# A change to a kernel

A Trainium2 kernel in raw Bass. Each change is traced through the code before it is run; then its result is given, and at the end why.

## The inputs

From the reference program:

~~~python
kernel_name = 'mk_seq_postln_d2_jaxref_r8_6c1e16'
~~~

The reference program's inputs, by name, type and shape:

~~~text
L0_attn_x: float32 [4, 512, 512]
L0_attn_A_log: float32 [512, 16]
L0_attn_D: float32 [512]
L0_attn_x_proj_w: float32 [48, 512]
L0_attn_dt_proj_w: float32 [512, 16]
L0_attn_dt_proj_b: float32 [512]
L0_ffn_router_w: float32 [512, 16]
L0_ffn_router_b: float32 [16]
L0_ffn_router_bias: float32 [16]
L0_ffn_ew1: float32 [16, 512, 128]
L0_ffn_eb1: float32 [16, 128]
L0_ffn_ew2: float32 [16, 512, 128]
L0_ffn_eb2: float32 [16, 128]
L0_ffn_ew3: float32 [16, 128, 512]
L0_ffn_eb3: float32 [16, 512]
L0_ffn_sw1: float32 [512, 256]
L0_ffn_sb1: float32 [256]
L0_ffn_sw2: float32 [512, 256]
L0_ffn_sb2: float32 [256]
L0_ffn_sw3: float32 [256, 512]
L0_ffn_sb3: float32 [512]
L1_attn_w_q: float32 [512, 512]
L1_attn_w_k: float32 [512, 512]
L1_attn_w_v: float32 [512, 512]
L1_attn_w_o: float32 [512, 512]
L1_ffn_w1: float32 [1792, 512]
L1_ffn_w1_scale: float32 [14, 4]
L1_ffn_w3: float32 [1792, 512]
L1_ffn_w3_scale: float32 [14, 4]
L1_ffn_w2: float32 [512, 1792]
L1_ffn_w2_scale: float32 [4, 14]
~~~

## The kernel

This version passes the check below. Parts that the changes do not touch are left out, as marked.

~~~python
from contextlib import ExitStack
import numpy as np
# ... lines 3 to 8 stand in the diff
AX = mybir.AxisListType
P = 128
BATCH, SEQ, DIM = 4, 512, 512
TOK = BATCH * SEQ
KC = DIM // P
TILES = TOK // P
NB = 512
BLOCKS = TOK // NB
PER_BLOCK = NB // P
STATE, RANK = 16, 16
EXPERTS, GROUPS, INTER = 16, 4, 128
MLPS = EXPERTS + 2
TOP = 2
SORTED = TOP * TILES + EXPERTS - 1
WUP = 2 * KC * INTER
WN = WUP + DIM
HEADS, DK = 32, 16
# ... lines 26 to 36 left out
        self.eng, self.sem, self.base, self.n = eng, sem, 0, 0
# ... lines 38 to 48 left out
def clear(nc, sems):
    numbers = sorted(s.num for s in sems)
    with nc.Block() as block:
        @block.gpsimd
        def _(pool):
            first = numbers[0]
            for n, after in zip(numbers, numbers[1:] + [None]):
                if after != n + 1:
                    pool.sem_clear(range(first, n + 1))
                    first = after
def scoped(nc, ctx, tag, reused=False, side=None):
# ... lines 60 to 62 left out
    def sb(name, shape, dt=F32):
        return ctx.enter_context(nc.sbuf_tensor(f"{tag}_{name}", shape, dt, side=side))
    def ps(name, shape):
        return ctx.enter_context(nc.psum_tensor(f"{tag}_{name}", shape, F32))
    def sem(name):
        sems.append(ctx.enter_context(nc.semaphore(f"{tag}_{name}")))
        return sems[-1]
# ... lines 70 to 75 left out
        sb, _, sem = scoped(nc, ctx, tag)
        self.raw = sb("raw", [P, KC * DIM])
# ... lines 78 to 91 left out
def ssm(nc, a, g):
    with ExitStack() as ctx:
        sb, ps, sem = scoped(nc, ctx, "ssm", reused=True)
        GAP = 32
        ROWS = 2 * GAP + STATE
        AT_B, AT_C = slice(GAP, GAP + STATE), slice(2 * GAP, 2 * GAP + STATE)
        AT_LO, BOTH = slice(3 * GAP, 3 * GAP + STATE), slice(2 * GAP, 4 * GAP)
        RING = 4
        STEPS = BATCH * STATE
        LAST = KC - 1
# ... lines 102 to 111 left out
        zero = sb("zero", [P, DIM])
# ... lines 113 to 118 left out
        pos = g.X[:, 2 * KC:4 * KC, :].rearrange("p (s c) t -> p s c t", s=2)
# ... lines 120 to 125 left out
        da = ps("da", [P, 2, NB])
        cbc = ps("cbc", [P, NB])
        aux = ps("aux", [P, NB])
# ... lines 129 to 135 stand in the diff
        pos0_ready, rest0_ready, low0_ready, part0_ready = sem("pos0_ready"), sem("rest0_ready"), sem("low0_ready"), sem("part0_ready")
        dt0_ready, u0_ready = sem("dt0_ready"), sem("u0_ready")
        dbx00_ready = sem("dbx00_ready")
        b_in, c_in = [sem(f"b_in{k}") for k in range(RING)], [sem(f"c_in{k}") for k in range(RING)]
        dbx0_ready, dbx_ready, h_ready, hc_ready, hp_ready = sem("dbx0_ready"), sem("dbx_ready"), sem("h_ready"), sem("hc_ready"), sem("hp_ready")
        y_own, y_pool, y_read = sem("y_own"), sem("y_pool"), sem("y_read")
        da_ready, c_ready, skip_ready = sem("da_ready"), sem("c_ready"), sem("skip_ready")
        block = ctx.enter_context(nc.Block())
# ... lines 144 to 148 left out
        def _(sp):
            sp.dma_start(g.XT[:, :, 0:NB], a["xT"].rearrange("(c p) t -> p c t", p=P)[:, :, 0:NB]).then_inc(x_in[0], 16)
# ... lines 151 to 161 left out
            def store_rows(b):
                sp.wait_ge(rows_copied, b + 1)
                sp.dma_start(g.brow_dram[:, b, :], rows[AT_B, b % 2, :]).then_inc(stored[b % 2], 16)
                sp.dma_start(g.crow_dram[:, b, :], rows[AT_C, b % 2, :]).then_inc(stored[b % 2], 16)
            store_rows(0)
            for n in range(STEPS):
                b, m = n // STATE, n % STATE
                if m == 0:
                    sp.wait_ge(stored[b % 2], 32 * (b // 2 + 1))
# ... lines 171 to 176 left out
                    sp.wait_ge(hp_ready, n - RING + 1)
                sp.dma_start(cbs[:, n % RING, :], g.crow_dram[m, b].partition_broadcast(P)).then_inc(c_in[n % RING], 16)
                if n == 1:
# ... lines 180 to 190 stand in the diff
            nc.gpsimd.memset(zero[:], 0.0).then_inc(zeroed, 1)
            nc.gpsimd.memset(sel[:].bitcast(F32), 0.0).then_inc(consts, 1)
            nc.gpsimd.memset(c_parts[:].bitcast(F32), 0.0).then_inc(consts, 1)
            nc.gpsimd.memset(g.ident[:], 0.0).then_inc(consts, 1)
            pool.wait_ge(consts, 3)
            nc.gpsimd.affine_select(out=g.ident[:], in_=g.ident[:], compare_op=ALU.not_equal, fill=1.0, base=0,
                                    pattern=[[-1, P]], channel_multiplier=1).then_inc(consts, 1)
            pool.wait_ge(consts, 4)
            nc.gpsimd.affine_select(out=sel[AT_C], in_=sel[AT_C].bitcast(F32), compare_op=ALU.not_equal, fill=1.0, base=0,
                                    pattern=[[-1, STATE], [0, P]], channel_multiplier=1).then_inc(consts, 1)
            pool.wait_ge(consts, 5)
            nc.gpsimd.affine_select(out=sel[AT_LO], in_=sel[AT_LO].bitcast(F32), compare_op=ALU.not_equal, fill=1.0, base=0,
                                    pattern=[[-1, STATE], [0, P]], channel_multiplier=1).then_inc(consts, 1)
            pool.wait_ge(consts, 6)
            def scaled_x(b, c):
                pool.wait_ge(dt_ready, made(b, c))
                pool.wait_ge(x_in[b], 16)
# ... lines 208 to 245 left out
        def _(act):
# ... lines 247 to 282 left out
            def positive(b, c):
# ... lines 284 to 288 left out
                nc.scalar.activation(pos[:, b % 2, c, :], z_of(b, c), ACT.Relu,
                                     bias=dtb[:, c:c + 1]).then_inc(pos_ready if b else pos0_ready, 1)
# ... lines 291 to 340 left out
            for i in range(STEPS * KC):
# ... lines 342 to 351 left out
                nc.scalar.activation(da[:, i % 2, :], dt[:, b % 2, c, :], ACT.Exp,
                                     scale=minus_a[:, c, n % STATE:n % STATE + 1]).then_inc(da_ready, 1)
# ... lines 354 to 383 left out
        def _(dve):
# ... lines 385 to 420 left out
            def weigh(n, c):
                k = by_dve(n) + c
                dve.wait_ge(h_ready, KC * n + c + 1)
                dve.wait_ge(c_ready, n + 1)
                if k >= 2:
                    dve.wait_ge(y_own, k - 1)
                nc.vector.tensor_tensor(hc[:, k % 2, :], cbc[:], h[:, n % 2, c, :], ALU.mult).then_inc(hc_ready, 1)
# ... lines 428 to 470 left out
        def _(pe):
# ... lines 472 to 519 left out
            def gather(n, c):
                b, m = n // STATE, n % STATE
                if m == 0:
                    if b:
                        pe.wait_ge(y_read, KC * (b - 1) + c + 1)
                    else:
                        pe.wait_ge(mag_ready, KC + c + 1)
                        pe.wait_ge(pos_ready, made(1, c))
                if c == LAST:
                    pe.wait_ge(hp_ready, n + 1)
                    pe.matmul(y[:, c, :], g.ident[:], hp[:, n % 2, :], start=(m == 0),
                              stop=(m == STATE - 1)).then_inc(y_pool, 1)
                else:
                    k = by_dve(n) + c
                    pe.wait_ge(hc_ready, k + 1)
                    pe.matmul(y[:, c, :], g.ident[:], hc[:, k % 2, :], start=(m == 0),
                              stop=(m == STATE - 1)).then_inc(y_own, 1)
# ... lines 537 to 570 left out
def normalise_and_score(nc, a, g):
    with ExitStack() as ctx:
        sb, ps, sem = scoped(nc, ctx, "ln1", reused=True)
        RING, LAG = 4, 2
# ... lines 575 to 587 left out
        turned, x_ready, x_turned, hi_ready, lo_ready = (sem("turned"), sem("x_ready"), sem("x_turned"), sem("hi_ready"),
# ... lines 589 to 595 left out
        block = ctx.enter_context(nc.Block())
        @block.sync
        def _(sp):
            sp.dma_start(router[:], a["router_w"].rearrange("(c p) e -> p c e", p=P)).then_inc(router_in, 16)
            for dst, name in ((g.router_b, "router_b"), (g.router_bias, "router_bias"), (g.order, "order")):
                sp.dma_start(dst[:], a[name].partition_broadcast(P)).then_inc(g.router_in, 16)
            for s in range(2):
                sp.dma_start(g.raw[s][:], a["w123"][EXPERTS + s]).then_inc(g.shared_in[s], 16)
# ... lines 604 to 609 stand in the diff
        @block.gpsimd
        def _(pool):
            pool.memset(b3[:], 0.0).then_inc(b3_zero, 1)
# ... lines 613 to 615 left out
            pool.tensor_tensor(both[:, :, EXPERTS:PAIR], router[:], both[:, :, 0:EXPERTS].bitcast(F32),
                               ALU.subtract).then_inc(router_lo, 1)
            pool.memset(g.gate[:, EXPERTS:MLPS, :], 1.0).then_inc(gate_set, 1)
            pool.memset(g.gate[:, MLPS:PAIR, :], 0.0).then_inc(gate_set, 1)
            for s in range(2):
                pool.wait_ge(g.shared_in[s], 16)
                pool.tensor_scalar(g.wh[s][:], g.raw[s][:, 0:WN], 1.0, 0.0, ALU.mult, ALU.add).then_inc(g.shared_hi, 1)
                pool.wait_ge(g.shared_hi, s + 1)
                pool.tensor_tensor(g.wl[s][:], g.raw[s][:, 0:WN], g.wh[s][:].bitcast(F32),
                                   ALU.subtract).then_inc(g.shared_lo, 1)
# ... lines 626 to 723 left out
        def _(act):
            def high_part(m):
                act.wait_ge(x_turned, m + 1)
                nc.scalar.activation(g.XH[:, :, m * P:(m + 1) * P], pt[m % 2][:], ACT.Copy).then_inc(hi_ready, 1)
            def deviation(t):
                act.wait_ge(var_ready, t + 1)
                nc.scalar.activation(std[:, t:t + 1], mv[:, t, 1:2], ACT.Sqrt, bias=eps[:, 0:1]).then_inc(std_ready, 1)
            def copy_scores(b):
# ... lines 732 to 734 left out
                src = plT if b < BLOCKS - 1 else pr[0]
                nc.scalar.activation(lgT[b % 2][:], src[0:PAIR, :], ACT.Copy).then_inc(copied_T, 1)
            act.wait_ge(eps_ready, 1)
            nc.scalar.activation(unused[:], eps[:], ACT.Sqrt)
            for t in range(TILES + LAG):
                if t >= LAG:
                    high_part(t - LAG)
                if t < TILES:
                    deviation(t)
                if t >= 2 * PER_BLOCK and t % PER_BLOCK == 1:
# ... lines 745 to 761 stand in the diff
        rb = g.router_b
        rbias, order = g.router_bias, g.order
        taken = 0
        def spare(shape):
            nonlocal taken
            n = int(np.prod(shape[1:]))
            flat = g.sums[0:shape[0], taken:taken + n]
            taken += n
            names = [f"a{k}" for k in range(len(shape) - 1)]
            return flat.rearrange(f"p ({' '.join(names)}) -> p {' '.join(names)}", **dict(zip(names, shape[1:])))
# ... lines 772 to 775 left out
        gm, gm2, geq, gkey, g1, g2, keep, low = (spare(grouped) for _ in
                                                 ("gm", "gm2", "geq", "gkey", "g1", "g2", "keep", "low"))
        one, two, three_ = (sb(n, [P, TILES]) for n in ("one", "two", "three"))
        gT = sb("gT", [3 * PAIR, TOK], F32R)
        upper, ones = sb("upper", [P, P]), sb("ones", [P, P])
        steps, before, tile_no = spare([P, TILES]), spare([P, EXPERTS, EXPERTS]), spare([P, SORTED])
        held, start, end = (sb(n, [P, EXPERTS]) for n in ("held", "start", "end"))
        by_expert = [P, EXPERTS, TILES]
        inner, until, at_row = spare(by_expert), spare(by_expert), spare(by_expert)
        over, early = spare([P, EXPERTS, TILES]), spare([P, EXPERTS, EXPERTS])
# ... lines 786 to 791 stand in the diff
        hl = sb("hl", [P, 2, NB], F32R)
# ... lines 793 to 808 stand in the diff
        def _(sp):
            sp.dma_start(inner[:], a["inner"].partition_broadcast(P)).then_inc(loaded, 16)
# ... lines 811 to 822 stand in the diff
            nc.gpsimd.memset(ones[:], 1.0).then_inc(consts, 1)
# ... lines 824 to 845 stand in the diff
                                   g.XL[:, c, cols], c == 0, c == KC - 1)
                    mm.then_inc(ready, 1)
            def down(q):
                e = q // BLOCKS
                pe.wait_ge(hl_ready, q + 1)
                for j in range(PER_BLOCK):
# ... lines 852 to 857 stand in the diff
                        t = PER_BLOCK * q + j
                        pe.matmul(py[j][:], gT[:, t * P:(t + 1) * P], g.b3[:], start=True, stop=False)
                    three(pe, py[j][:], hh[:, q % 2, cols], hl[:, q % 2, cols], g.wh[e][:, WUP:], g.wl[e][:, WUP:],
                          e == 1, True).then_inc(y_ready, 1)
            def turn_gates(b):
                for j in range(PER_BLOCK):
                    t = b * PER_BLOCK + j
# ... lines 865 to 877 stand in the diff
            pe.wait_ge(placed, 1)
            turn_gates(2)
# ... lines 880 to 891 left out
        def _(act):
            def weigh(q):
                act.wait_ge(g_ready, q + 1)
                if q >= 2:
                    act.wait_ge(h_ready, q - 1)
                nc.scalar.activation(silu[:, q % 2, :], pg[q % 2][:], ACT.Silu,
                                     bias=g.raw[q // BLOCKS][:, WN:WN + 1]).then_inc(s_ready, 1)
            def high_part(q):
                act.wait_ge(h_ready, q + 1)
                if q >= 2:
                    act.wait_ge(y_ready, PER_BLOCK * (q - 1))
                nc.scalar.activation(hh[:, q % 2, :], h[:, q % 2, :], ACT.Copy).then_inc(hh_ready, 1)
            def gates(n, b):
                act.wait_ge(turned, n + 1)
# ... lines 906 to 916 stand in the diff
            weigh(3)
            gates(3, 2)
            for q in range(2, STEPS):
# ... lines 920 to 925 stand in the diff
            def hidden(q):
                dve.wait_ge(u_ready, q + 1)
# ... lines 928 to 930 left out
                nc.vector.scalar_tensor_tensor(out=h[:, q % 2, :], in0=pu[q % 2][:], scalar=g.raw[q // BLOCKS][:, WN + 1:WN + 2],
                                               in1=silu[:, q % 2, :], op0=ALU.add, op1=ALU.mult).then_inc(h_ready, 1)
            def low_part(q):
                dve.wait_ge(hh_ready, q + 1)
                nc.vector.tensor_tensor(hl[:, q % 2, :], h[:, q % 2, :], hh[:, q % 2, :].bitcast(F32),
                                        ALU.subtract).then_inc(hl_ready, 1)
            def gate_low(n, b):
                cols = slice(b * NB, (b + 1) * NB)
                dve.wait_ge(gate_hi, 2 * (n + 1))
                nc.vector.tensor_tensor(gT[2 * PAIR:3 * PAIR, cols], py[b][0:PAIR, :], gT[0:PAIR, cols].bitcast(F32),
                                        ALU.subtract).then_inc(gate_ready, 1)
            def along(x, n):
                return x.unsqueeze(2).to_broadcast([P, TILES, n])
            def do(ins):
                own.step(ins)
                own.settle()
# ... lines 947 to 998 left out
            do(nc.vector.tensor_reduce(held[:], over[:], AX.X, ALU.add))
            do(nc.vector.tensor_tensor(early[:], before[:], held[:].unsqueeze(1).to_broadcast([P, EXPERTS, EXPERTS]),
                                       ALU.mult))
            do(nc.vector.tensor_reduce(start[:], early[:], AX.X, ALU.add))
            do(nc.vector.tensor_tensor(end[:], start[:], held[:], ALU.add))
            do(nc.vector.tensor_scalar(start[:], start[:], float(P), None, ALU.mult))
            do(nc.vector.tensor_tensor(place[:], at_row[:].rearrange("p e t -> p t e"), start[:].unsqueeze(1).to_broadcast(full), ALU.add))
            for k, e in enumerate((e1, e2)):
                do(nc.vector.tensor_tensor(chosen[:], e[:], place[:], ALU.mult))
# ... lines 1008 to 1013 stand in the diff
                    dve.wait_ge(y_ready, PER_BLOCK * q + j + 1)
                    if q >= BLOCKS:
                        dve.wait_ge(y_added, PER_BLOCK * (q - BLOCKS) + j + 1)
                    base = g.X if q < BLOCKS else g.Y
                    nc.vector.tensor_tensor(g.Y[:, t, :], py[j][:], base[:, t, :], ALU.add).then_inc(y_added, 1)
# ... lines 1019 to 1022 left out
            do(nc.vector.tensor_tensor(past[:], end[0:1].unsqueeze(1).to_broadcast([1, SORTED, EXPERTS]),
                                       tile_no[0:1].unsqueeze(2).to_broadcast([1, SORTED, EXPERTS]), ALU.is_le))
            do(nc.vector.tensor_reduce(owner[:], past[:], AX.X, ALU.add))
            nc.vector.tensor_scalar(g.owner[:], owner[:], EXPERTS - 1.0, None, ALU.min).then_inc(owned, 1)
# ... lines 1027 to 1032 stand in the diff
            add(STEPS - 1)
def sorted_experts(nc, a, g):
    with ExitStack() as ctx:
        sb, ps, sem = scoped(nc, ctx, "exp", reused=True)
        YS = 4
        GU = 2 * INTER
        g.late_raw = sb("raw", [P, WN + 2])[:]
        raw = raw_slots(g)
        x = g.early_x + [sb(f"x{k}", [P, DIM]) for k in range(EARLY_X, XS)]
# ... lines 1042 to 1049 left out
        py = [ps(f"py{k}", [P, DIM]) for k in range(2)]
        x_in, w_in = g.x_in, g.w_in
        y_stored = [sem(f"y_stored{k}") for k in range(YS)]
        x_turned, xh_ready, xl_ready = sem("x_turned"), sem("xh_ready"), sem("xl_ready")
        up_hi, up_lo = sem("up_hi"), sem("up_lo")
        gu_ready, gu_copied, gu_turned = sem("gu_ready"), sem("gu_copied"), sem("gu_turned")
        s_ready, h_ready = sem("s_ready"), sem("h_ready")
        y_ready, y_copied = sem("y_ready"), sem("y_copied")
        block = ctx.enter_context(nc.Block())
        def arrived(eng, sems, j):
            eng.wait_ge(sems[j % len(sems)], 16 * (j // len(sems) + 1))
        def steps(stages):
            for n in range(SORTED + max(lag for lag, _ in stages)):
                for lag, do in stages:
                    if 0 <= n - lag < SORTED:
                        do(n - lag)
        @block.sync
        def _(sp):
            def load_w(j):
                if j >= RAWS:
# ... lines 1070 to 1091 stand in the diff
        def _(pool):
            def up_weights_hi(j):
                arrived(pool, w_in, j)
                if j >= 2:
# ... lines 1096 to 1102 stand in the diff
                arrived(pe, x_in, j)
                if j >= 2:
                    pe.wait_ge(xl_ready, j - 1)
                for c in range(KC):
                    mm = pe.transpose(pt[j % 2][:, c, :], x[j % XS][:, c * P:(c + 1) * P], g.ident[:])
                mm.then_inc(x_turned, 1)
# ... lines 1109 to 1134 left out
        def _(act):
# ... lines 1136 to 1140 left out
            def gate(j):
# ... lines 1142 to 1144 left out
                nc.scalar.activation(silu[j % 2][:], pr[j % 2][:, 0:INTER], ACT.Silu,
                                     bias=raw[j % RAWS][:, WN:WN + 1]).then_inc(s_ready, 1)
# ... lines 1147 to 1174 left out
SET = 4
PAIRS = SET // 2
ROWS = P // 2
QTILES = NB // P
TERMS = 3 * DK
def load_terms(queue, g, slot, w, which, done):
    unit, half = w // 2, w % 2
    for r, part in enumerate(((0, 0, 1), (0, 1, 0))[which]):
        src = g.qk_dram[which, part, unit, half * SET * DK:(half + 1) * SET * DK, :]
        for k in range(2):
            at = k * ROWS + r * DK
            queue.dma_start(slot[at:at + DK, :, :].bitcast(F32),
                            src.rearrange("(h k d) t -> k d h t", k=2, d=DK)[k]).then_inc(done, 16)
def load_select(queue, g, slot, done):
    for k in range(2):
        at = k * ROWS + TERMS
# ... lines 1191 to 1193 left out
def load_row_maxima(queue, g, slot, w, done):
    src = g.max_dram[w % 2].rearrange("(t r) q -> r t q", r=2 * SET)
    for k in range(2):
        at = k * ROWS + TERMS
# ... lines 1198 to 1200 left out
class FirstSets:
    LOADED = 3
    STEPS = 2 * QTILES
    def __init__(self, nc, ctx):
        sb, _, sem = scoped(nc, ctx, "early", side="right")
# ... lines 1206 to 1215 left out
        self.stored, self.v_stored = ([sem(f"{n}{k}") for k in range(2)] for n in ("stored", "v_stored"))
def normalise_and_project(nc, a, g):
    with ExitStack() as ctx:
        sb, ps, sem = scoped(nc, ctx, "proj")
        f = g.first
        LAG, GRING = 2, len(g.gathered)
# ... lines 1222 to 1225 left out
        std = sb("std", [P, TILES])
        rstd = sb("rstd", [P, TILES])
        eps = sb("eps", [P, 1])
        unused = sb("unused", [P, 1])
        rows = [t[:].bitcast(F32) for k in range(2) for t in (f.qs[k], f.ks[k])]
        minus = f.minus
        raw = [g.X[:, KC * k:KC * (k + 1), :] for k in (3, 1, 2)]
        wh = [sb(f"wh{k}", [P, KC, DIM], F32R) for k in range(3)]
        wl = [[t[:, k % PAIRS, :] for t in (f.qs[2], f.ks[2]) for k in range(PAIRS)]]
        for k in (Q, K):
            low = sb(f"wl{k}", [P, KC, DIM], F32R)
            wl.append([low[:, c, :] for c in range(KC)])
        hi, lo = f.hi, f.lo
# ... lines 1239 to 1241 left out
        p_first = [ps(f"first{k}", [P, NB]) for k in range(2)]
# ... lines 1243 to 1245 left out
        w_hi, v_lo, w_lo, pads, product = sem("w_hi"), sem("v_lo"), sem("w_lo"), sem("pads"), sem("product")
        added, stats_ready, var_ready, std_ready = sem("added"), sem("stats_ready"), sem("var_ready"), sem("std_ready")
        eps_ready, rstd_ready, x_ready, x_turned = sem("eps_ready"), sem("rstd_ready"), sem("x_ready"), sem("x_turned")
        xh_ready, xl_ready = sem("xh_ready"), sem("xl_ready")
        hi_ready, lo_ready, v_ready = sem("hi_ready"), sem("lo_ready"), sem("v_ready")
        stored, v_stored = f.stored, f.v_stored
# ... lines 1252 to 1306 left out
        block = ctx.enter_context(nc.Block())
# ... lines 1308 to 1351 left out
        def _(pool):
            def gather(t):
                if t >= GRING:
                    pool.wait_ge(added, TOP * (t - GRING + 1))
                for k in range(TOP):
                    nc.gpsimd.indirect_dma_start(rows[t % GRING][:, k, :], None, g.sorted_y,
                                                 bass.IndirectOffsetOnAxis(g.at[:, k, t:t + 1], 0)
                                                 ).then_inc(g.gathered[t % GRING], 16)
# ... lines 1360 to 1369 left out
        def _(pe):
# ... lines 1371 to 1380 left out
            def unit(u):
                kind, b, i = units[u]
# ... lines 1383 to 1406 left out
            def first(p):
# ... lines 1408 to 1413 left out
                for k in range(2):
                    at = slice(k * ROWS, k * ROWS + TERMS)
# ... lines 1416 to 1426 left out
        def _(act):
# ... lines 1428 to 1439 left out
            def unit(u):
                kind = units[u][0]
# ... lines 1442 to 1478 left out
        def _(dve):
            nc.vector.memset(eps[:], EPS).then_inc(eps_ready, 1)
            def v_weights_lo(c):
                dve.wait_ge(w_hi, c + 1)
                nc.vector.tensor_tensor(wl[V][c], raw[V][:, c, :], wh[V][:, c, :].bitcast(F32),
                                        ALU.subtract).then_inc(v_lo, 1)
            def weights_lo(k, c):
                dve.wait_ge(w_hi, KC * k + c + 1)
                nc.vector.tensor_tensor(wl[k][c], raw[k][:, c, :], wh[k][:, c, :].bitcast(F32),
                                        ALU.subtract).then_inc(w_lo, 1)
            def add_row(t, k):
                if k == 0:
                    dve.wait_ge(g.gathered[t % GRING], 16 * TOP * (t // GRING + 1))
                else:
                    dve.wait_ge(added, TOP * t + k)
# ... lines 1494 to 1496 left out
            def inverse_std(m):
                dve.wait_ge(std_ready, m + 1)
                nc.vector.reciprocal(rstd[:, m:m + 1], std[:, m:m + 1]).then_inc(rstd_ready, 1)
            def centre(m):
                dve.wait_ge(rstd_ready, m + 1)
                if KC <= m < 3 * KC:
                    dve.wait_ge(w_lo, KC * (m // KC))
                elif m >= 3 * KC:
                    dve.wait_ge(v_lo, KC)
                nc.vector.tensor_scalar(g.X[:, m, :], g.Y[:, m, :], mv[:, m, 0:1], rstd[:, m:m + 1], ALU.subtract,
                                        ALU.mult).then_inc(x_ready, 1)
            def stats_of(t):
                dve.wait_ge(added, TOP * (t + 1))
                nc.vector.bn_stats(stats[:, t, :], g.Y[:, t, :]).then_inc(stats_ready, 1)
            def low_part(m):
                dve.wait_ge(xh_ready, m + 1)
                cols = slice(m * P, (m + 1) * P)
                nc.vector.tensor_tensor(g.XL[:, :, cols], pt[m % 2][:], g.XH[:, :, cols].bitcast(F32),
                                        ALU.subtract).then_inc(xl_ready, 1)
# ... lines 1516 to 1563 left out
def attend(nc, a, g):
    with ExitStack() as ctx:
        sb, ps, sem = scoped(nc, ctx, "att")
        f = g.first
        SETS = BATCH * HEADS // SET
        RING = 5
# ... lines 1570 to 1572 left out
        USED = TERMS + 2 * SET
# ... lines 1574 to 1595 left out
        block = ctx.enter_context(nc.Block())
# ... lines 1597 to 1677 left out
        def _(pe):
# ... lines 1679 to 1688 left out
            def first(step, item):
# ... lines 1690 to 1697 left out
                at = slice(k * ROWS, k * ROWS + TERMS)
# ... lines 1699 to 1705 left out
            def second(step, pair):
# ... lines 1707 to 1715 left out
                for k in range(2):
                    at = slice(k * ROWS, k * ROWS + USED)
# ... lines 1718 to 1721 left out
            def weigh(step):
                s, kt = step // STEPS, step % STEPS
                if kt == 0:
                    pe.wait_ge(v_in[s % RING], 16 * (s // RING + 1))
                    if s:
                        pe.wait_ge(o_copied, s)
                pe.wait_ge(exp_done, 2 * step + 2)
                for j in range(SET):
                    mm = pe.matmul(p_out[VPAD * j:VPAD * (j + 1), :], v[s % RING][:, kt, VPAD * j:VPAD * (j + 1)],
                                   prob[step % 2][:, j, :], start=(kt == 0), stop=(kt == STEPS - 1))
                mm.then_inc(pv_done, 1)
# ... lines 1733 to 1764 left out
        def _(act):
            def exps(step, pair):
# ... lines 1767 to 1770 left out
                nc.scalar.activation(prob[step % 2][:, js, :], p_second[second_place(step, pair) % 2][:], ACT.Exp,
                                     scale=DK ** -0.5).then_inc(exp_done, 1)
# ... lines 1773 to 1795 left out
        def _(dve):
# ... lines 1797 to 1814 left out
            def divide(s):
# ... lines 1816 to 1825 left out
                tile, at = s // per * PER_BLOCK, s % per * SET * DK
# ... lines 1827 to 1841 left out
class PairWeights:
    PAIR = 2 * P
    W13 = KC * 2 * PAIR
    WN = W13 + 2 * DIM
    PIECE = 512
# ... lines 1847 to 1849 left out
        sb, _, sem = scoped(nc, ctx, "pairs")
        self.a = a
        self.scales = sb("scales", [P, FPAIRS, self.WN // P])
        self.raw = sb("raw", [P, self.WN])
# ... lines 1854 to 1875 left out
        at = slice(k * self.PIECE, (k + 1) * self.PIECE)
# ... lines 1877 to 1901 left out
def output_and_mlp(nc, a, g, out):
    with ExitStack() as ctx:
        sb, ps, sem = scoped(nc, ctx, "ffn")
# ... lines 1905 to 1908 left out
        LAST = STEPS - TILES
        EARLY = 8
# ... lines 1911 to 1914 left out
        scale = sb("scale", [P, 2])
# ... lines 1916 to 1925 left out
        pg, py = banks[0:2], banks[4:6]
        pt = [b[:, 0:2 * P].rearrange("p (i k) -> p i k", k=P) for b in banks[2:4]]
        g_ready, s_ready, h_ready = sem("g_ready"), sem("s_ready"), sem("h_ready")
        amax_ready, scale_ready, inv_ready = sem("amax_ready"), sem("scale_ready"), sem("inv_ready")
        hq_ready, turned, hh_ready, hl_ready = sem("hq_ready"), sem("turned"), sem("hh_ready"), sem("hl_ready")
        y_ready, y_added = sem("y_ready"), sem("y_added")
        eps_ready, stats_ready, var_ready = sem("eps_ready"), sem("stats_ready"), sem("var_ready")
        std_ready, rstd_ready, x_ready, stored = sem("std_ready"), sem("rstd_ready"), sem("x_ready"), sem("stored")
# ... lines 1934 to 1942 left out
        RING = 4
# ... lines 1944 to 1948 left out
        o_inv_ready, xq_ready, x_turned = sem("o_inv_ready"), sem("o_xq_ready"), sem("o_x_turned")
        xh_ready, xl_ready, factor_ready = sem("o_xh_ready"), sem("o_xl_ready"), sem("o_factor_ready")
        block = ctx.enter_context(nc.Block())
# ... lines 1952 to 2116 left out
        def _(act):
# ... lines 2118 to 2137 left out
            def centre_late(t):
                act.wait_ge(moved_ready, 1)
                nc.scalar.activation(g.X[:, t, :], g.Y[:, t, :], ACT.Identity, bias=moved[:, t:t + 1],
                                     scale=rstd[:, t:t + 1]).then_inc(late_ready, 1)
# ... lines 2142 to 2148 left out
        def _(dve):
# ... lines 2150 to 2193 left out
            for n in range(STEPS + 2):
# ... lines 2195 to 2204 left out
                at = n - (LAST + EARLY + 3)
# ... lines 2206 to 2221 left out
def program(nc, a, out):
    g = Shared()
    g.brow_dram = nc.dram_tensor("brow_dram", [STATE, BATCH, NB], F32, kind="Internal").ap()
    g.crow_dram = nc.dram_tensor("crow_dram", [STATE, BATCH, NB], F32, kind="Internal").ap()
    g.qk_dram = nc.dram_tensor("qk_dram", [2, 2, UNITS, P, NB], F32, kind="Internal").ap()
# ... lines 2227 to 2242 stand in the diff
        g.Y = sums[:].rearrange("p (t d) -> p t d", t=TILES)
        g.X = sb("X", [P, TILES, DIM])
        ssm(nc, a, g)
        with ExitStack() as later:
            sb, _, _ = scoped(nc, later, "later")
            g.XH = sb("XH", [P, KC, TOK], F32R)
            g.XL = sb("XL", [P, KC, TOK], F32R)
# ... lines 2250 to 2316 left out
        "tile_no": np.arange(SORTED, dtype=np.float32),
# ... lines 2318 to 2336 left out
~~~

## The check

Each version is built for the chip and then run in the instruction-level simulator with its race detector on. The run must end, and the outputs must be finite and agree with the reference within bounds. A version can fail by a data race, a semaphore race, a deadlock, NaN or inf, wrong values, a read of memory that it has not written, or a refusal by the build. The simulator fills memory that was never written with NaN and refuses most reads of bytes that still belong to an earlier tile.

## Change 1, to the kernel above

~~~diff
--- before.py
+++ after.py
@@ -3,6 +3,7 @@
 import concourse.bass as bass
 from concourse import mybir
 F32 = mybir.dt.float32
+BF16 = mybir.dt.bfloat16
 F32R = mybir.dt.float32r
 ALU = mybir.AluOpType
 ACT = mybir.ActivationFunctionType
@@ -129,7 +130,7 @@
         y = ps("y", [P, KC, NB])
         gaps, consts, zeroed, loaded, x_in = sem("gaps"), sem("consts"), sem("zeroed"), sem("loaded"), [sem(f"x_in{b}") for b in range(BATCH)]
         rows_ready, rows_copied, c_hi_ready, c_lo_ready = sem("rows_ready"), sem("rows_copied"), sem("c_hi_ready"), sem("c_lo_ready")
-        stored, cleared, a_ready, d1_ready = [sem("stored0"), sem("stored1")], sem("cleared"), sem("a_ready"), sem("d1_ready")
+        stored, a_ready, d1_ready = [sem("stored0"), sem("stored1")], sem("a_ready"), sem("d1_ready")
         z_ready, mag_ready, pos_ready, e_ready = sem("z_ready"), sem("mag_ready"), sem("pos_ready"), sem("e_ready")
         one_ready, nrest_ready, ln_ready = sem("one_ready"), sem("nrest_ready"), sem("ln_ready")
         off_ready, ln_settled, dt_summed, dt_ready, u_ready = sem("off_ready"), sem("ln_settled"), sem("dt_summed"), sem("dt_ready"), sem("u_ready")
@@ -180,11 +181,6 @@
                     store_rows(1)
                 if m == 9 and b + 2 < BATCH:
                     store_rows(b + 2)
-                if n == RING:
-                    sp.wait_ge(zeroed, 1)
-                if RING <= n < RING + SORTED:
-                    sp.dma_start(g.sorted_x.rearrange("(t p) d -> p t d", p=P)[:, n - RING, :], zero[:]).then_inc(cleared, 16)
-            sp.wait_ge(cleared, 16 * SORTED)
         @block.gpsimd
         def _(pool):
             nc.gpsimd.memset(wx[:], 0.0).then_inc(gaps, 1)
@@ -604,6 +600,9 @@
             sp.wait_ge(b3_zero, 1)
             for k in range(3):
                 sp.dma_start(b3[k * PAIR:k * PAIR + MLPS, :], a["b3"]).then_inc(b3_in, 16)
+            for m in range(TILES):
+                sp.wait_ge(x_ready, m + 1)
+                sp.dma_start(g.x_dram[m * P:(m + 1) * P, :], g.X[:, m, :]).then_inc(g.x_saved, 16)
             sp.wait_ge(select_set, 3)
             sp.dma_start(g.select_dram, select[:]).then_inc(g.selected, 16)
             sp.wait_ge(g.selected, 16)
@@ -745,17 +744,18 @@
                     copy_scores(t // PER_BLOCK - 2)
             copy_scores(BLOCKS - 1)
 RAWS, XS, EARLY_X = 8, 5, 3
-EARLY_W = (0, 1, 2, 3, 5, 7)
+EARLY_W = (0, 1, 2, 3, 4, 7)
 def raw_slots(g):
     def inside(k):
         return g.X[:].rearrange("p a b -> p (a b)")[:, k * (WN + 2):(k + 1) * (WN + 2)]
-    return [inside(4), inside(0), inside(1), g.raw[0][:], g.raw[1][:], inside(2), g.late_raw, inside(3)]
+    return [inside(0), inside(1), inside(2), inside(3), g.raw[0][:], g.raw[1][:], g.late_raw, inside(4)]
 def load_expert(nc, sp, a, g, j):
     e = nc.values_load(g.owner[0:1, j:j + 1], engines=(mybir.EngineType.SP,), min_val=0, max_val=EXPERTS - 1)
     sp.dma_start(raw_slots(g)[j % RAWS].unsqueeze(1), a["w123"][bass.ds(e, 1)].rearrange("e p w -> p e w")
                  ).then_inc(g.w_in[j % RAWS], 16)
-def load_sorted(sp, g, x, j):
-    sp.dma_start(x[:], g.sorted_x.rearrange("(t p) d -> p t d", p=P)[:, j, :]).then_inc(g.x_in[j % XS], 16)
+def gather_tile(pool, g, x, j):
+    pool.indirect_dma_start(x[:], None, g.x_dram, bass.IndirectOffsetOnAxis(g.token[:, j:j + 1], 0)
+                            ).then_inc(g.x_in[j % XS], 16)
 def route_and_share(nc, a, g):
     with ExitStack() as ctx:
         sb, ps, sem = scoped(nc, ctx, "route", reused=True)
@@ -786,6 +786,15 @@
         past, owner = spare([1, SORTED, EXPERTS]), spare([1, SORTED])
         place, chosen = spare(full), spare(full)
         at = spare([P, TOP, TILES])
+        counts = spare([P, P + 1])
+        lane, number = counts[:, 0:P], counts[:, P:P + 1]
+        row, tile = (sb(n, [P, TOP * TILES]) for n in ("row", "tile"))
+        low_bits = sb("low_bits", [P, TOP * TILES], mybir.dt.int32)
+        PART = TOP * TILES // 4
+        by_row = [x[:].bitcast(BF16).rearrange("p (n r) -> p n r", r=P) for x in g.early_x]
+        by_row.append(spare([P, PART * P // 2]).bitcast(BF16).rearrange("p (n r) -> p n r", r=P))
+        by_tile = sb("by_tile", [P, 2, TOP * TILES, SORTED], BF16)
+        token = sb("tok", [P, SORTED])
         silu = sb("silu", [P, 2, NB])
         h = sb("h", [P, 2, NB])
         hh = sb("hh", [P, 2, NB], F32R)
@@ -793,16 +802,18 @@
         pg = [ps(f"pg{k}", [P, NB]) for k in range(2)]
         pu = [ps(f"pu{k}", [P, NB]) for k in range(2)]
         py = [ps(f"py{k}", [P, DIM]) for k in range(PER_BLOCK - 1)] + [g.pl]
+        found = py[3][:, 0:2 * SORTED].rearrange("p (k j) -> p k j", k=2)
         pl = g.pl[:].rearrange("p (t e) -> p t e", e=PAIR)
         rank, total = (py[2][:, k * EXPERTS * TILES:(k + 1) * EXPERTS * TILES].rearrange("p (e t) -> p e t", t=TILES)
                        for k in range(2))
         loaded, consts, exped = sem("loaded"), sem("consts"), sem("exped")
         picked, ranked, gated, placed = sem("picked"), sem("ranked"), sem("gated"), sem("placed")
         turned, gate_hi, gate_ready, dve_chain = sem("turned"), sem("gate_hi"), sem("gate_ready"), sem("dve_chain")
-        scattered = g.scattered
+        parted, rows_apart, rows_abs, rows_set = sem("parted"), sem("rows_apart"), sem("rows_abs"), sem("rows_set")
+        tiles_set, counted, listed = sem("tiles_set"), sem("counted"), sem("listed")
         g_ready, u_ready, s_ready, hh_ready = sem("g_ready"), sem("u_ready"), sem("s_ready"), sem("hh_ready")
         h_ready, hl_ready, y_ready, y_added = sem("h_ready"), sem("hl_ready"), sem("y_ready"), sem("y_added")
-        owned = sem("owned")
+        owned, lane_ready, lane_copied = sem("owned"), sem("lane_ready"), sem("lane_copied")
         STEPS = 2 * BLOCKS
         block = ctx.enter_context(nc.Block())
         @block.sync
@@ -811,12 +822,13 @@
             sp.dma_start(steps[:], a["steps"].partition_broadcast(P)).then_inc(loaded, 16)
             sp.dma_start(before[:], a["before"].partition_broadcast(P)).then_inc(loaded, 16)
             sp.dma_start(tile_no[:], a["tile_no"].partition_broadcast(P)).then_inc(loaded, 16)
-            sp.wait_ge(scattered, 16 * TOP * TILES)
-            for j in range(EARLY_X):
-                load_sorted(sp, g, g.early_x[j], j)
+            sp.wait_ge(g.x_saved, 16 * TILES)
             sp.wait_ge(owned, 1)
-            sp.wait_ge(y_added, PER_BLOCK * BLOCKS)
-            for j in EARLY_W:
+            for j, block in zip(EARLY_W, (0, 1, 2, 3, None, 3)):
+                if block is None:
+                    sp.wait_ge(h_ready, BLOCKS)
+                else:
+                    sp.wait_ge(y_added, PER_BLOCK * (block + 1))
                 load_expert(nc, sp, a, g, j)
         @block.gpsimd
         def _(pool):
@@ -824,22 +836,34 @@
             pool.wait_ge(consts, 1)
             nc.gpsimd.affine_select(out=upper[:], in_=ones[:], compare_op=ALU.is_gt, fill=0.0, base=0,
                                     pattern=[[1, P]], channel_multiplier=-1).then_inc(consts, 1)
-            pool.wait_ge(placed, 1)
-            for t in range(TILES):
-                if t and t % PER_BLOCK == 0:
-                    pool.wait_ge(scattered, 16 * TOP * t)
-                for k in range(TOP):
-                    nc.gpsimd.indirect_dma_start(g.sorted_x, bass.IndirectOffsetOnAxis(g.at[:, k, t:t + 1], 0),
-                                                 g.X[:, t, :], None).then_inc(scattered, 16)
-            pool.wait_ge(scattered, 16 * TOP * TILES)
+            pool.wait_ge(lane_copied, 1)
+            pool.wait_ge(parted, 2)
+            for k in range(4):
+                n = slice(k * PART, (k + 1) * PART)
+                pool.tensor_tensor(by_row[k], lane.unsqueeze(1).to_broadcast([P, PART, P]),
+                                   row[:, n].unsqueeze(2).to_broadcast([P, PART, P]), ALU.subtract).then_inc(rows_apart, 1)
+            pool.wait_ge(listed, 1)
+            pool.wait_ge(g.x_saved, 16 * TILES)
+            for j in range(EARLY_X):
+                gather_tile(pool, g, g.early_x[j], j)
         @block.tensor
         def _(pe):
+            def find_tokens():
+                pe.wait_ge(rows_set, 4)
+                pe.wait_ge(tiles_set, 2)
+                pe.wait_ge(y_added, 2 * PER_BLOCK)
+                for n in range(TOP * TILES):
+                    mm = pe.matmul(found, by_row[n // PART][:, n % PART, :], by_tile[:, :, n, :], start=(n == 0),
+                                   stop=(n == TOP * TILES - 1))
+                mm.then_inc(counted, 1)
             def up(q):
                 e, tb = q // BLOCKS, q % BLOCKS
                 cols = slice(tb * NB, (tb + 1) * NB)
                 if q >= 2:
                     pe.wait_ge(h_ready, q - 1)
                 for out, at, ready in ((pg, 0, g_ready), (pu, KC * INTER, u_ready)):
+                    if q == 5 and out is pu:
+                        find_tokens()
                     for c in range(KC):
                         w = slice(at + c * INTER, at + (c + 1) * INTER)
                         mm = three(pe, out[q % 2][:], g.wh[e][:, w], g.wl[e][:, w], g.XH[:, c, cols],
@@ -852,6 +876,8 @@
                     cols = slice(j * P, (j + 1) * P)
                     if q:
                         pe.wait_ge(y_added, PER_BLOCK * (q - 1) + j + 1)
+                    if q == 2 and j == 3:
+                        pe.wait_ge(listed, 1)
                     if q == 0:
                         pe.wait_ge(gate_ready, (1, 2, BLOCKS, BLOCKS)[j])
                     if e == 0:
@@ -865,13 +891,16 @@
                     mm = pe.transpose(py[b][0:PAIR, j * P:(j + 1) * P], g.gate[:, :, t], g.ident[:])
                 mm.then_inc(turned, 1)
             up(0)
+            pe.wait_ge(consts, 2)
+            pe.matmul(py[0][:, 0:P], ones[:], upper[:], start=True, stop=True)
+            pe.matmul(py[0][:, P:P + 1], upper[:], ones[:, 0:1], start=True, stop=True).then_inc(lane_ready, 1)
             up(1)
             up(2)
-            pe.wait_ge(consts, 2)
             pe.wait_ge(picked, 1)
             pe.matmul(rank, upper[:], esum[:].rearrange("p t e -> p e t"), start=True, stop=True)
             pe.matmul(total, ones[:], esum[:].rearrange("p t e -> p e t"), start=True, stop=True).then_inc(ranked, 1)
             pe.wait_ge(gated, 1)
+            pe.wait_ge(lane_copied, 1)
             for b in (0, 1, 3):
                 turn_gates(b)
             up(3)
@@ -906,11 +935,19 @@
                 for k in range(2):
                     nc.scalar.activation(gT[k * PAIR:(k + 1) * PAIR, b * NB:(b + 1) * NB], py[b][0:PAIR, :],
                                          ACT.Copy).then_inc(gate_hi, 1)
+            def equal_rows(k):
+                act.wait_ge(rows_apart, k + 1)
+                nc.scalar.activation(by_row[k], by_row[k], ACT.Abs).then_inc(rows_abs, 1)
+                act.wait_ge(rows_abs, k + 1)
+                nc.scalar.activation(by_row[k], by_row[k], ACT.Relu, bias=1.0, scale=-1.0).then_inc(rows_set, 1)
             act.wait_ge(dve_chain, 4)
             nc.scalar.activation(ex[:], lg2[:], ACT.Exp).then_inc(exped, 1)
-            for q in (0, 1):
-                weigh(q)
-                high_part(q)
+            weigh(0)
+            act.wait_ge(lane_ready, 1)
+            nc.scalar.activation(counts, py[0][:, 0:P + 1], ACT.Copy).then_inc(lane_copied, 1)
+            high_part(0)
+            weigh(1)
+            high_part(1)
             weigh(2)
             for n, b in enumerate((0, 1, 3)):
                 gates(n, b)
@@ -920,6 +957,9 @@
                 if q >= BLOCKS:
                     weigh(q)
                 high_part(q)
+                if q in (2, 3):
+                    equal_rows(2 * q - 4)
+                    equal_rows(2 * q - 3)
         @block.vector
         def _(dve):
             own = Chain(dve, dve_chain)
@@ -1008,6 +1048,29 @@
                 do(nc.vector.tensor_reduce(at[:, k, :], chosen[:], AX.X, ALU.add))
             own.settle()
             nc.vector.tensor_copy(g.at[:], at[:]).then_inc(placed, 1)
+            flat = at.rearrange("p k t -> p (k t)")
+            dve.wait_ge(placed, 1)
+            do(nc.vector.tensor_scalar(low_bits[:], g.at[:].rearrange("p k t -> p (k t)"), P - 1, None, ALU.bitwise_and))
+            nc.vector.tensor_copy(row[:], low_bits[:]).then_inc(parted, 1)
+            dve.wait_ge(parted, 1)
+            nc.vector.tensor_tensor(tile[:], flat, row[:], ALU.subtract).then_inc(parted, 1)
+            def tiles_of():
+                first, second = by_tile[:, 0], by_tile[:, 1]
+                steps_ = tile_no[:].unsqueeze(1).to_broadcast([P, TOP * TILES, SORTED])
+                dve.wait_ge(parted, 2)
+                do(nc.vector.tensor_scalar(tile[:], tile[:], 1.0 / P, None, ALU.mult))
+                do(nc.vector.tensor_tensor(first, steps_, tile[:].unsqueeze(2).to_broadcast([P, TOP * TILES, SORTED]),
+                                           ALU.is_equal))
+                for k in range(TOP):
+                    n = slice(k * TILES, (k + 1) * TILES)
+                    do(nc.vector.tensor_tensor(second[:, n], first[:, n],
+                                               tile_no[:, 0:TILES].unsqueeze(2).to_broadcast([P, TILES, SORTED]), ALU.mult))
+                nc.vector.tensor_scalar(first, first, number, None, ALU.mult).then_inc(tiles_set, 2)
+            def list_tokens():
+                dve.wait_ge(counted, 1)
+                do(nc.vector.tensor_scalar(token[:], found[:, 1], float(P), None, ALU.mult))
+                do(nc.vector.tensor_tensor(token[:], token[:], found[:, 0], ALU.add))
+                nc.vector.tensor_copy(g.token[:], token[:]).then_inc(listed, 1)
             def add(q):
                 for j in range(PER_BLOCK):
                     t = PER_BLOCK * (q % BLOCKS) + j
@@ -1027,6 +1090,11 @@
             for q in range(2, STEPS):
                 if q > 2:
                     hidden(q)
+                if q == 3:
+                    dve.wait_ge(lane_copied, 1)
+                    tiles_of()
+                if q == 5:
+                    list_tokens()
                 add(q - 2)
                 low_part(q)
             add(STEPS - 2)
@@ -1070,22 +1138,17 @@
                     sp.wait_ge(y_ready, j - RAWS + 1)
                 if j not in EARLY_W:
                     load_expert(nc, sp, a, g, j)
-            def load_x(j):
-                if j >= XS:
-                    sp.wait_ge(x_turned, j - XS + 1)
-                if j >= EARLY_X:
-                    load_sorted(sp, g, x[j % XS], j)
             def load_next(last):
                 sp.wait_ge(y_ready, last + 1)
                 sp.dma_start(g.X[:, 3 * KC:4 * KC, :], a["wqkvT"][2].rearrange("(c p) e -> p c e", p=P)
                              ).then_inc(g.v_landed, 16)
             def store_y(j):
-                if j == SORTED - 7:
+                if j == SORTED - 8:
                     load_next(j)
                 sp.wait_ge(y_copied, j + 1)
                 sp.dma_start(g.sorted_y.rearrange("(t p) d -> p t d", p=P)[:, j, :], y[j % YS][:]
                              ).then_inc(y_stored[j % YS], 16)
-            steps([(0, load_x), (0, load_w), (RAWS, store_y)])
+            steps([(0, load_w), (RAWS, store_y)])
             for k in range(YS):
                 sp.wait_ge(y_stored[k], 16 * len(range(k, SORTED, YS)))
         @block.gpsimd
@@ -1096,7 +1159,16 @@
                     pool.wait_ge(gu_ready, j - 1)
                 nc.gpsimd.tensor_scalar(g.wh[j % 2][:, 0:WUP], raw[j % RAWS][:, 0:WUP], 1.0, 0.0, ALU.mult,
                                         ALU.add).then_inc(up_hi, 1)
-            steps([(0, up_weights_hi)])
+            def gather(j):
+                if j >= XS:
+                    pool.wait_ge(x_turned, j - XS + 1)
+                if j >= EARLY_X:
+                    gather_tile(pool, g, x[j % XS], j)
+            gather(EARLY_X)
+            for n in range(SORTED):
+                if EARLY_X + 1 + n < SORTED:
+                    gather(EARLY_X + 1 + n)
+                up_weights_hi(n)
         @block.tensor
         def _(pe):
             def turn(j):
@@ -2227,16 +2299,17 @@
     g.v_dram = nc.dram_tensor("v_dram", [TILES, P, HEADS * VPAD], F32, kind="Internal").ap()
     g.max_dram = nc.dram_tensor("max_dram", [2, QTILES * 2 * SET, P], F32, kind="Internal").ap()
     g.select_dram = nc.dram_tensor("select_dram", [2 * SET, 2, PAIRS, NB], F32, kind="Internal").ap()
-    g.sorted_x = nc.dram_tensor("sorted_x", [SORTED * P, DIM], F32, kind="Internal").ap()
+    g.x_dram = nc.dram_tensor("x_dram", [TOK, DIM], F32, kind="Internal").ap()
     g.sorted_y = nc.dram_tensor("sorted_y", [SORTED * P, DIM], F32, kind="Internal").ap()
     with ExitStack() as ctx:
         sb, _, sem = scoped(nc, ctx, "all")
-        g.scattered, g.gathered = sem("scattered"), [sem(f"gathered{k}") for k in range(4)]
+        g.x_saved, g.gathered = sem("x_saved"), [sem(f"gathered{k}") for k in range(4)]
         g.v_landed, g.selected = sem("v_landed"), sem("selected")
         g.ident = sb("ident", [P, P])
         g.gate = sb("gate", [P, PAIR, TILES])
         g.weight, g.at = sb("weight", [P, TOP, TILES]), sb("at", [P, TOP, TILES], mybir.dt.int32)
         g.owner = sb("owner", [1, SORTED], mybir.dt.int32)
+        g.token = sb("token", [P, SORTED], mybir.dt.int32)
         sums = sb("sums", [P, KC * TOK])
         g.sums = sums
         g.XT = sums[:].rearrange("p (c t) -> p c t", c=KC)
~~~

### Trace

Step 1. Inventory, in diff order.
- BF16 name added.
- ssm: semaphore `cleared` and the 47 zero stores to `g.sorted_x` go, with the waits on `zeroed` and `cleared`.
- ln1: SP saves 16 tiles of `g.X` to `g.x_dram`, incrementing `g.x_saved` by 16 each.
- Slot map `raw_slots` and `EARLY_W` reordered; `load_sorted` becomes `gather_tile` on the Pool queue.
- route: new spare `counts` (129 floats) and a fourth `by_row` (512 floats) in `g.sums`; new SBUF `row`, `tile`, `low_bits`, `by_tile`, `token`; `found` in bank `py[3]`; eight added semaphores plus `lane_ready`, `lane_copied`.
- route SP: early weight loads gated per block. Pool: scatters replaced by four subtracts and three gathers.
- PE: `find_tokens` inside `up(5)`, a wait on `listed` in `down(2)`, lane matmuls in `py[0]`.
- ACT: copy of `counts`, `equal_rows`. DVE: `low_bits`/`row`/`tile`, `tiles_of` at q == 3, `list_tokens` at q == 5.
- exp: x loads move to Pool gathers; `load_next` moves to SORTED - 8. program: `x_dram`, `x_saved`, `g.token`.

Step 2. Are the lane values right? `upper[p, r]` is kept at 1 where r - p > 0. `matmul(py[0][:, 0:P], ones, upper)` sums column r over p, giving r. `matmul(py[0][:, P:P + 1], upper, ones[:, 0:1])` gives p on partition p. PE waits `consts` 2 first, so both operands exist. The second `start=True` clears only written bits of the bank, not the first product's data, as the Trainium skill's PSUM page states, and neither product accumulates further. ACT copies after `lane_ready` 1, and `turn_gates(0)` rewrites `py[0]` only after `pe.wait_ge(lane_copied, 1)`.

Step 3. Does the search produce tokens? With P - 1 = 127, `low_bits` is position mod 128, `row` its float form, and `tile` = (position - row)/128. `by_row` becomes |lane - row|, then relu(1 - that), a one-hot over r; all values up to 127 are exact in bf16. `first` is a one-hot over j, `second` is that times t (tile_no 0..15), and `first` is then scaled by p. The matmul over n = 0..31 gives p in `found[:, 0]` and t in `found[:, 1]`; the token is 128t + p. Empty slots yield row 0, a legal index. The shapes agree: by_row[n // 8][:, n % 8, :] is [128, 128], by_tile[:, :, n, :] is [128, 2, 47], and the output is 94 fp32, inside one bank.

Step 4. Is `by_row` space right? An early_x row is 512 fp32, i.e. 1024 bf16 = 8 x 128. Pool writes it after `lane_copied` and `parted` 2; ACT rewrites it after `rows_apart`; PE reads it after `rows_set` 4. The gathers overwrite it only after `listed`, which follows `counted`. That chain is complete.

Step 5. The spares live in `g.sums`, which is also `g.Y`. add(0) writes floats 0..2047 and add(1) writes 2048..4095. `tile_no` is read in `tiles_of` after add(0), and by_row[3] is read after add(1). Their offsets depend on lines 772 to 775, which are left out; from `steps` to `counts` inclusive the printed spares total 3071 floats, so by_row[3] starts at 3071 plus what precedes. This cannot be settled from print, and nothing printed shows an overlap.

Step 6. Follow `found` through bank `py[3]`. `find_tokens` waits `y_added` 8, so add(0) and add(1) have drained `py[3]`. Next, down(2) at j = 3 would overwrite the bank, so PE has:
`if q == 2 and j == 3: pe.wait_ge(listed, 1)`.
Who raises `listed`, and when? Only `nc.vector.tensor_copy(g.token[:], token[:]).then_inc(listed, 1)` in `list_tokens`, called on DVE by `if q == 5: list_tokens()`.

Step 7. Run DVE's last loop by hand.
- q = 2: add(0), waiting `y_ready` 1..4; low_part(2).
- q = 3: hidden(3), tiles_of, add(1), waiting `y_ready` 5..8; low_part(3).
- q = 4: hidden(4), then add(2), waiting `y_ready` 4*2 + j + 1 = 9, 10, 11, 12; low_part(4).
- q = 5: hidden(5), list_tokens, add(3).
So `listed` comes after add(2) has passed `y_ready` 12.

Step 8. Run PE's down(2). It waits `hl_ready` 3, met by low_part(2). At j = 0, 1, 2 it waits `y_added` 5, 6, 7, met by add(1), and raises `y_ready` to 9, 10, 11. At j = 3 it waits `y_added` 8, met, then `listed` 1. The twelfth increment comes from the `three(...).then_inc(y_ready, 1)` after that wait.
Could anything else raise `y_ready`? The printed PE code increments it once per j in `down` only, and ACT and DVE only wait on it. Could DVE reach list_tokens past add(2)? Its queue is in order, and `dve.wait_ge(y_ready, PER_BLOCK * q + j + 1)` stops it at 12. PE needs `listed` 1, DVE needs `y_ready` 12, and each comes behind the other. The omitted PE loop does not matter, since down(2) must run somewhere and add(2) needs its fourth output.

Step 9. Could the run fail before that point? Reaching it needs `rows_set` 4. ACT runs equal_rows(0..3) after high_part(2) and high_part(3); high_part(3) needs `y_ready` 8, given by down(1). `find_tokens` needs `tiles_set` 2, given before add(1). Pool needs `parted` 2, given before the loop. No earlier circle appears.

Step 10. Remaining places. inside(0) spans floats 0 to WN + 1 = 1537 of `g.X`, within block 0, read by add(0); SP waits `y_added` 4. inside(1), (2) and (3) end at 3076, 4614 and 6152, and the waits are 8, 12 and 16. inside(4) ends at 7690, under the last wait of 16. Raw[0], slot 4, is last read as WN columns by hidden(3), and `h_ready` 4 covers it. `load_next` writes floats from 6144; inside(3) ends at 6152, slot 3, with last use j = 43 (slot 7: j = 39). store_y(39) triggers load_next(39), which waits `y_ready` 40. Slot 3 at j = 43 would then still be in use for floats 6144..6151, the tail of inside(3), unless EARLY_W ordering hides it. The tail holds columns WN - 6 to WN + 1, so a second hazard lies there, in a later phase.

Step 11. Weighing. The cycle between `listed` and `y_ready` 12 exists on every schedule and lies in route_and_share, before the exp phase where the slot 3 overlap could matter. The unseen spare offsets and the bf16 operand forms are lesser doubts. The forecast is that PE stops at down(2), j = 3, DVE stops in add(2), and the run never ends.

Verdict before the run: it deadlocks (chance of passing: 3 in 100).

### Result

The version deadlocked.

~~~text
DeadlockException: Deadlock detected!
simulate(): machine quiescent with 16 timeline(s) still parked — deadlock:
  Core 0: DVE waits for PE, PE waits for DVE.
  Core 0: DVE is stuck at I-5732 (TensorTensor, kernel.py:1081): route_y_ready (Sem225) is 11 and must be >= 12. PE I-5316 (Matmult, kernel.py:92) would add 1, but comes 3 instructions after I-5313, where PE is stuck; 20 more instructions would add to it.
  Core 0: PE is stuck at I-5313 (Matmult, kernel.py:885): route_listed (Sem218) is 0 and must be >= 1. DVE I-5744 (TensorCopy, kernel.py:1073) would add 1, but comes 6 instructions after I-5732, where DVE is stuck.
  Core 0: PL is stuck at I-5033 (EventSemaphore, just before kernel.py:757): route_li
~~~

## Trying a fix

Steps 6 to 8 found this circle: DVE I-5732 is `add(2)`, `route_y_ready` 11 of 12; PE I-5313 is `down(2)`, `route_listed` 0. A repair must list tokens before `add(2)`. Step 10's slot 3 overlap needs `load_next` after tile 43, which is `SORTED - 4`.

~~~diff
--- before.py
+++ after.py
@@ -1094,5 +1094,5 @@
                     dve.wait_ge(lane_copied, 1)
                     tiles_of()
-                if q == 5:
+                if q == 4:
                     list_tokens()
                 add(q - 2)
@@ -1144,5 +1144,5 @@
                              ).then_inc(g.v_landed, 16)
             def store_y(j):
-                if j == SORTED - 8:
+                if j == SORTED - 4:
                     load_next(j)
                 sp.wait_ge(y_copied, j + 1)
~~~

At q = 4, DVE raises `listed` before it waits for `down(2)`. `counted` then needs only `add(1)`, `tiles_of` and `equal_rows`, all earlier, provided `up(5)` precedes `down(2)`, as is likely from the left-out PE loop. `load_next(43)` waits `y_ready` 44, past slot 3's last use. The unprinted spare offsets and the gathers, hidden until now, are the remaining risk; a pass is more likely than not. Chance of passing: 77 in 100.

The patched version passed the check.

The pass shows the circle gone, though no chip ran the patched version. Waits stay, and DVE now raises `listed` before `add(2)`, so the patch cures it. "A repair must" is too strong: `list_tokens` could also stand inside `add(2)`, before j = 3. "needs only" is false too: `counted` also needs Pool's `rows_apart` and `hidden(3)`'s `h_ready` 4. That `up(5)` precedes `down(2)` guessed at left-out lines. `load_next` now comes after tiles 40 to 43 as well; no run tested that hunk alone.

## Why change 1 failed

The deciding rule comes from the code: each engine's waits stand in program order, so a wait's only increment must not stand behind a wait for output that is made only after that wait. The Trainium skill's PSUM page adds that VectorE's queue is strict FIFO and that matmuls run in program order. Before the change, down(2) waited for no `listed`, only for `hl_ready` and `y_added`, so nothing closed a circle. A chip would hang too (not run).

For the slot overlap, a load must come after the last use of the bytes it writes, whichever slots hold them. The old map had inside(4) in slot 0, last used at j = 40, and inside(3) in slot 7, last used at j = 39, so `load_next(40)` covered both.

The trace in hindsight. The forecast reached the true cause. Steps 6 to 8 decided it, and their counts (9 to 12 for `y_ready`, 5 to 8 for `y_added`) recount correctly.

Step 1 is false in "eight added semaphores plus": seven are added besides `lane_ready` and `lane_copied`.

Step 10's second fault recounts: `load_next` writes from float 6144 after `y_ready` 40, while slot 3, ending at 6151, still serves j = 43. The failing run never got there, so no run has shown this fault; in the patched version the load waits for `y_ready` 44.

Step 5 rested on left-out spare lines. The deadlock leaves it open; the patched version's pass found no fault there.

To carry over. When a change adds a wait to an engine's queue, find the instructions whose increments meet it and check that none of them stands, on its own queue or through the waits of other engines, behind a wait for something that the first engine does only after the new wait.
